# A change to a kernel

A Trainium2 kernel in raw Bass. Each change is traced through the code before it is run; then its result is given, and at the end why.

## The inputs

From the reference program:

~~~python
kernel_name = 'mk_hybrid_d1_jaxref_r8_4b864a'
~~~

The reference program's inputs, by name, type and shape:

~~~text
L0_attn_a_hidden_states: float32 [32, 256, 128]
L0_attn_a_Wq: float32 [128, 128]
L0_attn_a_bq: float32 [128]
L0_attn_a_Wk: float32 [128, 128]
L0_attn_a_bk: float32 [128]
L0_attn_a_Wv: float32 [128, 128]
L0_attn_a_bv: float32 [128]
L0_attn_a_rel_bias: float32 [32, 16]
L0_attn_b_qkv_proj: float32 [384, 128]
L0_attn_b_qkv_bias: float32 [384]
L0_attn_b_out_proj: float32 [128, 128]
L0_attn_b_out_bias: float32 [128]
L0_ffn_sg: float32 [352, 128]
L0_ffn_su: float32 [352, 128]
L0_ffn_sd: float32 [128, 352]
L0_ffn_rg: float32 [7, 352, 128]
L0_ffn_ru: float32 [7, 352, 128]
L0_ffn_rd: float32 [7, 128, 352]
L0_ffn_wr: float32 [7, 128]
L0_ffn_rb: float32 [7]
~~~

## The kernel

This version passes the check below. Parts that the changes do not touch are left out, as marked.

~~~python
import numpy as np
import concourse.bass as bass
from concourse import mybir
F32 = mybir.dt.float32
F32R = mybir.dt.float32r
BF16 = mybir.dt.bfloat16
I32 = mybir.dt.int32
U32 = mybir.dt.uint32
ALU = mybir.AluOpType
ACT = mybir.ActivationFunctionType
AX = mybir.AxisListType
P = 128
BATCH, SEQ, D = 32, 256, 128
HEADS, DH = 16, 8
BUCKETS = 32
ROUTED, INNER = 7, 352
CHUNK = 512
TOK = CHUNK // P
TOKENS = BATCH * SEQ
PASSES = TOKENS // CHUNK
GROUPS = HEADS // 4
UNITS = 2 * HEADS
EPS = 1e-5
MAGIC = float(0x5F3759DF)
# ... lines 25 to 31 stand in the diff
Z_RING, PT_RING, NM_RING = 4, 8, 8
DVE_COPIES = (3, 11, 19, 27)
BLOCK = CHUNK
# ... lines 35 to 41 stand in the diff
HIGH_Q, HIGH_K = (0, 1), (0, 2)
C_ID, C_IOTA = 0, P
C_RANK = C_IOTA + 8
C_IDS = C_RANK + 8
C_TAIL = C_IDS + 2 * 2 * TOK
C_HEAD = C_TAIL + TOK
C_KEPT = C_BEFORE = C_HEAD + 4
C_HOT = C_BEFORE + P
# ... lines 50 to 56 stand in the diff
    c[:, C_ID:C_ID + P] = np.eye(P)
    c[:, C_IOTA:C_IOTA + 8] = np.arange(8)
    c[:, C_RANK:C_RANK + 8] = REGION * np.arange(8)
# ... lines 60 to 79 left out
def block_constants():
    c = np.zeros((1, B_ALL), np.float32)
    e = np.arange(8)
    c[0, B_STEP:B_STEP + 16] = BLOCK * np.arange(16)
    c[0, B_UPTO:B_UPTO + 64] = (e[None, :] <= e[:, None]).reshape(-1)
# ... lines 85 to 90 stand in the diff
        self.kind, self.i = kind, i
        self.g = i if kind == "A" else i + PASSES
        self.first = isinstance(i, int) and i == 0
    def count(self, per, n):
        per = per if isinstance(per, dict) else {"A": per, "B": per}
        before = 0 if self.kind == "A" else PASSES * per["A"]
        return self.i * per[self.kind] + (CREDIT + before + n)
    def before(self, per, n=0):
        return self.count(per, -n)
class Block:
# ... lines 101 to 107 stand in the diff
        self.last = isinstance(i, int) and self.number == BLOCKS - 1
    def next(self):
        return Block(self.kind, self.i, self.k + 1)
    def previous(self):
# ... lines 112 to 120 stand in the diff
    "spread": {"sync": 4.0}, "vcopy": {"pool": 0.5},
    "keep": {"pool": 0.7}, "scores": {"pe": 0.45, "dve": 1.0, "act": 1.0}, "probs": {"pe": 0.6, "act": 0.6, "dve": 0.7},
    "mix": {"pe": 1.0, "dve": 0.45}, "context": {"pe": 0.3, "dve": 0.6, "pool": 0.4},
    "bscores": {"pe": 1.0, "dve": 1.4, "act": 0.65}, "bprobs": {"dve": 0.72}, "bmix": {"pe": 1.7, "dve": 0.6},
    "bturn": {"pe": 0.6, "act": 0.6}, "bout": {"pe": 1.25, "dve": 0.7},
    "begin": {"pool": 0.7}, "stats2": {"dve": 1.8}, "newton2": {"pool": 4.0}, "xn2": {"dve": 1.5}, "rows": {"pool": 1.2},
# ... lines 127 to 132 left out
FLOW = ("pe", "act", "dve", "pool", "sync")
# ... lines 134 to 261 left out
    last = UNITS + (LEAD["A"] if lead else 0)
# ... lines 263 to 287 left out
    return eng in WORK[step]
def order(kind, experts, units, head):
    left = {e: [] for e in FLOW}
    needs, tail = {}, {}
# ... lines 292 to 308 left out
    done, free, out = {}, {e: 0.0 for e in FLOW}, {e: [] for e in FLOW}
# ... lines 310 to 333 left out
def run_passes(engine, name, kind, experts, units, head, before=lambda: None, after=lambda: None):
    def run(steps, this, following, ahead):
        before()
        for group, step, n in steps[name]:
            if group == 0:
                experts(this, step, n)
            elif group == 2:
                head(ahead, step, n)
            elif step in ("scores", "probs") and n >= UNITS:
                units(ahead, step, n - UNITS)
            else:
                units(following, step, n)
        after()
# ... lines 347 to 352 left out
def spread(ap, axis, n):
    ap = ap.unsqueeze(axis)
    shape = list(ap.shape)
    shape[axis] = n
    return ap.broadcast_to(shape)
def program(nc, x, w_qk, b_qk, w_vvo, b_rows, rel, w_shared, w_routed, wd, wr, const, bconst, out):
    def sb(name, shape, dt=F32):
        return nc.alloc_sbuf_tensor(name, shape, dt)
    cst = sb("cst", [P, C_KEPT])
    ident = cst[:, C_ID:C_ID + P]
    bcst = sb("bcst", [1, B_ALL])
    before = sb("before", [P, P], BF16)
# ... lines 365 to 399 left out
    h1F = sb("h1F", [P, TOK, D])
    xo = sb("xo", [P, TOK, D])
    xs = sb("xs", [P, 2, TOK, ROW])
# ... lines 403 to 423 left out
    index = sb("index", [P, 2, TOK], I32)
# ... lines 425 to 428 left out
    needed = sb("needed", [1, 8])
    upto = sb("upto", [1, 8, 8])
    ends = sb("ends", [1, 8])
# ... lines 432 to 448 stand in the diff
    flip = probT[:, 1, 0:P]
    before_raw = probT[:, 1, P:2 * P]
    ws_raw = probT[:, 2:4, 0:INNER]
    BANKS = ("S0", "S1", "T0", "T1", "O", "E0", "E1", "Y")
    bank = {n: nc.alloc_psum_tensor(f"bank_{n}", [P, 512], F32) for n in BANKS}
# ... lines 454 to 457 left out
    x2 = nc.dram_tensor("x2", [TOKENS + BLOCK, D], F32).ap()
    regions = nc.dram_tensor("regions", [ROUTED * REGION + BLOCK, ROW], F32).ap()
    w_parts = nc.dram_tensor("w_parts", [2 * ROUTED, P, 2 * INNER], F32).ap()
    sem = nc.alloc_semaphore
    setup_landed, weights_landed = sem("setup_landed"), sem("weights_landed")
    trev_stored, bias_landed = sem("trev_stored"), sem("bias_landed")
    flipped, bias_ready = sem("flipped"), sem("bias_ready")
    setup_dve, setup_pe, setup_pool, spare_rows = sem("setup_dve"), sem("setup_pe"), sem("setup_pool"), sem("spare_rows")
    ws_landed, ws_cut = sem("ws_landed"), sem("ws_cut")
    raw_landed, part_ready, part_stored = sem("raw_landed"), sem("part_ready"), sem("part_stored")
    x_landed, moments1, rstd1, normed1 = sem("x_landed"), sem("moments1"), sem("rstd1"), sem("normed1")
    turned1, xnT_ready, qk_done, qk_high, qk_out = sem("turned1"), sem("xnT_ready"), sem("qk_done"), sem("qk_high"), sem("qk_out")
    v_done, v_out, v_copied = sem("v_done"), sem("v_out"), sem("v_copied")
    spread_landed = [sem(f"spread_landed_{g}") for g in range(GROUPS)]
    kept, scored, biased, exp_done = sem("kept"), sem("scored"), sem("biased"), sem("exp_done")
    transposed, copied_act, copied_dve = sem("transposed"), sem("copied_act"), sem("copied_dve")
    mixed, oT_ready, context_turned, context_out, h1_part = (
        sem("mixed"), sem("oT_ready"), sem("context_turned"), sem("context_out"), sem("h1_part"))
    b_scored, b_biased, b_exp, b_turned = sem("b_scored"), sem("b_biased"), sem("b_exp"), sem("b_turned")
    b_mixed, b_context, ctx_turned, ctxT_ready, b_outed, h1_done = (
        sem("b_mixed"), sem("b_context"), sem("ctx_turned"), sem("ctxT_ready"), sem("b_outed"), sem("h1_done"))
    h1F_ready, moments2, rstd2, normed2 = sem("h1F_ready"), sem("moments2"), sem("rstd2"), sem("normed2")
    rows_ready, turned2, xf_ready, xh_ready, xl_ready = (
        sem("rows_ready"), sem("turned2"), sem("xf_ready"), sem("xh_ready"), sem("xl_ready"))
    logits_done, lg_ready, gap_ready, e2_ready = sem("logits_done"), sem("lg_ready"), sem("gap_ready"), sem("e2_ready")
    marked, ranked, placed, indexed, tallied, scattered = (
        sem("marked"), sem("ranked"), sem("placed"), sem("indexed"), sem("tallied"), sem("scattered"))
    gate_done, th_ready, a_ready, up_done, h_ready = (
        sem("gate_done"), sem("th_ready"), sem("a_ready"), sem("up_done"), sem("h_ready"))
    down_done, summed, ended, xo_ready, stored = sem("down_done"), sem("summed"), sem("ended"), sem("xo_ready"), sem("stored")
# ... lines 488 to 498 stand in the diff
    CONTEXTS = A_ONLY(2 * GROUPS)
    BY_ACT = A_ONLY(UNITS - len(DVE_COPIES))
    BY_DVE = A_ONLY(len(DVE_COPIES))
    passed = {}
    def alone(eng):
        if eng not in passed:
            passed[eng] = sem(f"passed_{len(passed)}")
        eng.sem_inc(passed[eng], 1)
    def landed(p):
        return (p.i + 1) * 16 if p.kind == "A" else (p.i + 1) * 64 + 16 * PASSES
    def scattered_before(p):
        return CLEARED + p.g * (16 * 2 * TOK)
# ... lines 511 to 514 left out
    def wait_copy(eng, p, n):
        back = [m for m in range(UNITS) if copier(m) == copier(n)]
        upto = sum(m <= n for m in back) if n >= 0 else sum(m <= n + UNITS for m in back) - len(back)
# ... lines 518 to 521 left out
    def copy_probs(eng, copy, done, p, n):
        eng.wait_ge(transposed, p.count(A_ONLY(UNITS), n + 1))
        eng.wait_ge(mixed, p.count(CONTEXTS, (n - PT_RING) // 4 + 1))
        copy(probT[:, n % PT_RING, :], bank[f"T{n % 2}"][:, :]).then_inc(done, 1)
# ... lines 526 to 534 stand in the diff
    with nc.Block() as block:
        @block.sync
        def _(sp):
            sp.sem_inc(stored, 16)
# ... lines 539 to 546 left out
            sp.dma_start(bcst[:, :], bconst).then_inc(setup_landed, 16)
            def load(p):
                sp.wait_ge(normed1, p.before(1))
                sp.wait_ge(kept, p.before(1))
                if p.kind == "A":
                    src = x[bass.ds(p.i * CHUNK, CHUNK), :].rearrange("(t p) d -> p t d", p=P)
# ... lines 553 to 559 stand in the diff
                if step == "load" and not (p.kind == "A" and p.first):
                    load(p)
                elif step == "spread":
# ... lines 563 to 566 left out
                    for c in range(4):
                        for m, (dst, high) in enumerate(((qx, HIGH_Q), (kx, HIGH_K))):
                            src = (qk_hi if c in high else qk_lo)[32 * n:32 * n + 32, m, :]
                            sp.dma_start(dst[c:P:4, n, :].bitcast(F32), src.bitcast(F32)).then_inc(spread_landed[n], 16)
            def experts(p, step, n):
                if step == "raw":
                    sp.wait_ge(part_ready, p.count(A_ONLY(2), 0))
                    sp.dma_start(raw[:, :], w_routed[bass.ds(p.i, 1), :, :].rearrange("a p c -> (a p) c")
                                 ).then_inc(raw_landed, 16)
                elif step == "lay":
                    sp.wait_ge(part_ready, p.count(A_ONLY(2), 2))
                    sp.dma_start(w_parts[bass.ds(p.i, 1), :, :].rearrange("a p c -> (a p) c"),
# ... lines 579 to 586 left out
            sp.dma_start(bc[:, 0:width], bass.AP(b_rows.tensor, b_rows.offset, [[0, P], [1, width]])
                         ).then_inc(weights_landed, 16)
            sp.dma_start(router[:, 0:7], wr).then_inc(weights_landed, 16)
            sp.dma_start(wds[:, :, :], wd[ROUTED]).then_inc(weights_landed, 16)
# ... lines 591 to 594 left out
            skewed = bass.AP(trev_dram.tensor, trev_dram.offset, [[1, P], [512, HEADS], [1, 3 * P]])
            sp.dma_start(bias_a, skewed).then_inc(bias_landed, 16)
            for kind in "AB":
                run_passes(sp, "sync", kind, experts, units, head)
                layer = "AB".index(kind)
                sp.wait_ge(table_ready, layer + 1)
                sp.wait_ge(scattered, CLEARED + (layer + 1) * PASSES * 16 * 2 * TOK)
                sp.wait_ge(part_stored, 16 + 16 * 2 * ROUTED)
                for e in range(ROUTED):
                    at_row = sp.value_load(tails[0:1, e:e + 1], min_val=0, max_val=ROUTED * REGION - BLOCK)
# ... lines 605 to 627 stand in the diff
            for s in (kept, rstd1, rstd2, v_copied, h1_part, h1F_ready, rows_ready, xh_ready, xl_ready, part_ready):
                pool.sem_inc(s, CREDIT)
            steps = [0]
# ... lines 631 to 635 left out
            def then(instruction):
                mark_step(instruction)
                settle()
# ... lines 639 to 642 left out
            def rstd(k, done):
                v, yy, a, b = (rs[:, k, m, :] for m in range(4))
                then(pool.tensor_scalar(v, moments[:, k, :, 1], EPS, None, ALU.add))
                then(pool.tensor_scalar(yy.bitcast(I32), v.bitcast(I32), -0.5, MAGIC, ALU.mult, ALU.add))
                for m in range(NEWTON):
                    then(pool.tensor_tensor(a, yy, yy, ALU.mult))
                    then(pool.tensor_tensor(b, a, v, ALU.mult))
                    then(pool.tensor_scalar(a, b, -0.5, 1.5, ALU.mult, ALU.add))
                    last = pool.tensor_tensor(yy, yy, a, ALU.mult)
                    if m < NEWTON - 1:
                        then(last)
                last.then_inc(done, 1)
            def head(p, step, n):
                if step == "newton1":
                    pool.wait_ge(moments1, p.count(1, 1))
                    pool.wait_ge(normed1, p.before(1))
                    alone(pool)
# ... lines 660 to 675 left out
            def units(p, step, n):
                if step == "keep":
                    pool.wait_ge(x_landed, landed(p))
# ... lines 679 to 685 left out
                elif step == "context":
# ... lines 687 to 691 left out
                    pool.tensor_tensor(dst, dst, ctxt[:, n % 2, :, :], ALU.add).then_inc(h1_part, 1)
            def experts(p, step, n):
# ... lines 694 to 706 left out
                elif step == "rows":
# ... lines 708 to 712 left out
                    pool.tensor_scalar(ids[:, :, :], ids[:, :, :], float(CHUNK if p.kind == "A" else 4 * TOK), None, ALU.add
                                       ).then_inc(rows_ready, 1)
                elif step == "cut2":
                    if n == 0:
                        pool.wait_ge(xf_ready, p.count(1, 1))
                        pool.wait_ge(up_done, p.before(NT))
                        alone(pool)
                        pool.tensor_copy(xh[:, :], xf[:, :]).then_inc(xh_ready, 1)
                    else:
                        pool.wait_ge(xh_ready, p.count(1, 1))
                        alone(pool)
                        pool.tensor_tensor(xl[:, :], xf[:, :], xh[:, :].bitcast(F32), ALU.subtract).then_inc(xl_ready, 1)
                elif step == "scatter":
                    k, t = n // TOK, n % TOK
                    if n == 0:
# ... lines 728 to 730 left out
                        alone(pool)
                    pool.indirect_dma_start(
                        out=regions[:, :], out_offset=bass.IndirectOffsetOnAxis(ap=index[:, k, t:t + 1], axis=0),
                        in_=xs[:, k, t, :], in_offset=None).then_inc(scattered, 16)
                elif step == "part":
                    if n == 0:
                        pool.wait_ge(raw_landed, p.i * 16 + 16)
                        pool.wait_ge(part_stored, p.i * 16 + 16)
                        alone(pool)
                        pool.tensor_copy(part[:, 0, :], raw[:, :]).then_inc(part_ready, 1)
                    else:
                        pool.wait_ge(part_ready, p.count(A_ONLY(2), 1))
                        alone(pool)
                        pool.tensor_tensor(part[:, 1, :], raw[:, :], part[:, 0, :].bitcast(F32), ALU.subtract
# ... lines 745 to 774 stand in the diff
            pool.tensor_tensor(ws[:, :, 1, :], ws_raw, ws[:, :, 0, :].bitcast(F32), ALU.subtract).then_inc(ws_cut, 1)
            pool.wait_ge(weights_landed, 6 * 16)
            for kind in "AB":
                layer = "AB".index(kind)
# ... lines 779 to 784 stand in the diff
        def _(act):
            for s in (exp_done, copied_act, xnT_ready, qk_high, b_exp, ctxT_ready, xf_ready, e2_ready, th_ready, summed,
                      xbh_ready, b_th, y_ready):
                act.sem_inc(s, CREDIT)
            def head(p, step, n):
                half = "AB".index(p.kind)
                if step == "turn1":
                    act.wait_ge(turned1, p.count(1, 1))
                    act.wait_ge(v_done, p.before(1))
                    act.activation(xnT[:, :], bank["E0"][:, :], ACT.Copy).then_inc(xnT_ready, 1)
                elif step == "qk" and p.kind == "A":
# ... lines 796 to 799 left out
                    act.activation(qk_hi[:, n, :], bank[("E1", "E0")[n]][:, :], ACT.Identity, bias=bcol[:, half, n:n + 1]
                                   ).then_inc(qk_high, 1)
                elif step == "qk":
                    act.wait_ge(qk_done, p.count(2, n + 1))
                    act.wait_ge(b_scored, p.before(B_ONLY(GROUPS)))
                    if n == 0:
                        act.activation(qb[:, :], bank["E1"][:, :], ACT.Identity, bias=bcol[:, half, 0:1]).then_inc(qk_out, 1)
                    else:
                        for h in range(4):
                            src = bank["E0"][:, :].rearrange("p (t j m) -> p t j m", t=TOK, j=4)
# ... lines 810 to 828 left out
            def experts(p, step, n):
# ... lines 830 to 837 left out
                elif step == "gate":
                    lo, hi = TILES[n]
                    act.wait_ge(gate_done, p.count(NT, n + 1))
                    act.wait_ge(h_ready, p.count(NT, n - 1))
                    act.activation(th[0:hi - lo, n % 2, :], bank["E0"][0:hi - lo, :], ACT.Tanh, scale=0.5).then_inc(th_ready, 1)
# ... lines 843 to 854 left out
            def gate_of(b, n):
                lo, hi = TILES[n]
# ... lines 857 to 859 left out
                act.activation(th[0:hi - lo, k % 2, :], pair(k)[0][0:hi - lo, :], ACT.Tanh, scale=0.5).then_inc(b_th, 1)
            def high_of(b):
                act.wait_ge(x_turned, b.count(1, 1))
                act.wait_ge(b_up, b.count(NT, -NT))
                act.activation(xbh[b.k % 2][:, :], bank["E0"][:, :], ACT.Copy).then_inc(xbh_ready, 1)
            def sum_of(b):
                act.wait_ge(b_down, b.count(NT, NT))
                act.wait_ge(y_turned, b.count(1, 0))
                act.activation(y[:, :], bank["Y"][:, :], ACT.Copy).then_inc(y_ready, 1)
# ... lines 869 to 890 left out
        def _(dve):
# ... lines 892 to 898 left out
            dve.memset(tail[:, :, :], 0.0).then_inc(setup_dve, 1)
# ... lines 900 to 904 left out
            for half in range(2):
                dve.tensor_scalar(bcol[:, half, 0:1], bcol[:, half, 0:1], SCALE, None, ALU.mult).then_inc(setup_dve, 1)
                dve.tensor_scalar(proj[:, half, 0, :], proj[:, half, 0, :], SCALE, None, ALU.mult).then_inc(setup_dve, 1)
            dve.tensor_scalar(kcol[:, :], cst[:, C_HEAD:C_HEAD + 4], bcol[:, 1, 1:2], None, ALU.mult).then_inc(setup_dve, 1)
# ... lines 909 to 915 left out
            def then(instruction):
                mark_step(instruction)
                settle()
# ... lines 919 to 922 left out
            def moments_of(source, k, done):
# ... lines 924 to 928 left out
                last.then_inc(done, 1)
            def normalise(source, dst, k, done):
# ... lines 931 to 933 left out
                last.then_inc(done, 1)
            def head(p, step, n):
                if step == "stats1":
                    dve.wait_ge(x_landed, landed(p))
# ... lines 938 to 943 left out
                elif step == "qk":
# ... lines 945 to 950 left out
                    dve.scalar_tensor_tensor(out=qk_lo[:, n, :], in0=bank[("E1", "E0")[n]][:, :], scalar=bcol[:, half, n:n + 1],
                                             in1=qk_hi[:, n, :].bitcast(F32), op0=ALU.add, op1=ALU.subtract).then_inc(qk_out, 1)
                elif step == "v":
# ... lines 954 to 956 left out
                    dve.tensor_tensor(vnew[:, :, :], bank["E1"][:, :].rearrange("p (t d) -> p t d", t=TOK),
                                      spread(bc[:, m * P:(m + 1) * P], 1, TOK), ALU.add).then_inc(v_out, 1)
            def units(p, step, n):
# ... lines 960 to 977 left out
                elif step == "context":
# ... lines 979 to 982 left out
                    dve.tensor_tensor(ctxt[:, n % 2, :, :].rearrange("p t (j d) -> p (t j) d", d=DH), o[:, :, 0:DH],
                                      spread(rec[:, 0:8], 2, DH), ALU.mult).then_inc(context_out, 1)
                elif step == "bscores":
# ... lines 986 to 989 left out
                    dve.tensor_tensor(z[:, n, :].rearrange("p (h m) -> p h m", m=32), sc,
                                      spread(maxb[:, n, :], 2, 32), ALU.subtract).then_inc(b_biased, 1)
# ... lines 992 to 995 left out
                elif step == "bmix":
# ... lines 997 to 1000 left out
                    dve.tensor_tensor(ctxb[:, n, :].rearrange("p (h d) -> p h d", d=DH), o[:, :, 0:DH],
                                      spread(rec[:, :], 2, DH), ALU.mult).then_inc(b_context, 1)
                elif step == "bout":
# ... lines 1004 to 1006 left out
                    dve.tensor_tensor(h1[:, :, :], h1[:, :, :], o, ALU.add).then_inc(h1_done, 1)
            def route(p, n):
# ... lines 1009 to 1025 left out
                else:
                    dve.wait_ge(ranked, p.before(1))
                    dve.tensor_tensor(mark[:, :, :], hot2[:, 0, :, :], hot2[:, 1, :, :], ALU.add).then_inc(marked, 1)
            def experts(p, step, n):
# ... lines 1030 to 1045 left out
                elif step == "share":
# ... lines 1047 to 1056 left out
                    else:
# ... lines 1058 to 1060 left out
                        dve.tensor_scalar(xs[:, :, :, D], share[:, 1:3, :], 0.5, None, ALU.mult).then_inc(weighed, 1)
                elif step == "rank":
                    if n == 0:
                        dve.wait_ge(ranked, p.count(1, 1))
                        dve.tensor_tensor(place[:, :, :], bank["Y"][:, 0:8 * TOK].rearrange("p (t e) -> p t e", t=TOK),
                                          spread(cst[:, C_RANK:C_RANK + 8], 1, TOK), ALU.add).then_inc(placed, 1)
# ... lines 1067 to 1079 left out
                    else:
                        settle()
                        dve.tensor_tensor(so_far[:, :], so_far[:, :], in_pass[:, :], ALU.add).then_inc(tallied, 1)
                elif step == "gate":
                    lo, hi = TILES[n]
                    dve.wait_ge(th_ready, p.count(NT, n + 1))
                    a = th[0:hi - lo, n % 2, :]
                    dve.scalar_tensor_tensor(out=a, in0=a, scalar=1.0, in1=bank["E0"][0:hi - lo, :], op0=ALU.add,
                                             op1=ALU.mult).then_inc(a_ready, 1)
                elif step == "up":
                    lo, hi = TILES[n]
# ... lines 1091 to 1093 left out
                    dve.tensor_tensor(hid[0:hi - lo, n, :], th[0:hi - lo, n % 2, :], bank["E1"][0:hi - lo, :], ALU.mult
                                      ).then_inc(h_ready, 1)
                elif step == "end":
# ... lines 1097 to 1099 left out
                    dve.tensor_tensor(xo[:, :, :], bank["Y"][:, :].rearrange("p (t d) -> p t d", t=TOK), h1F[:, :, :], ALU.add
                                      ).then_inc(xo_ready, 1)
            def make_table(layer):
                dve.wait_ge(counted, layer + 1)
                count_afresh()
                then(dve.tensor_copy(found[:, :], bank["Y"][0:1, 0:8]))
                then(dve.tensor_tensor(steps16[:, :, :], spread(found[:, :], 2, 16), spread(bcst[:, B_STEP:B_STEP + 16], 1, 8),
                                       ALU.is_gt))
                then(dve.tensor_reduce(needed[:, :], steps16[:, :, :], AX.X, ALU.add))
                then(dve.tensor_tensor(upto[:, :, :], spread(needed[:, :], 1, 8),
                                       bcst[:, B_UPTO:B_UPTO + 64].rearrange("p (a b) -> p a b", a=8), ALU.mult))
                then(dve.tensor_reduce(ends[:, :], upto[:, :, :], AX.X, ALU.add))
                then(dve.tensor_tensor(past[:, :, :], spread(bcst[:, B_NUMBER:B_NUMBER + BLOCKS], 2, ROUTED),
# ... lines 1113 to 1125 stand in the diff
                dve.tensor_tensor(tails[:, :], found[:, :], bcst[:, B_BASE:B_BASE + 8], ALU.add).then_inc(table_ready, 1)
            def low_of(b):
                dve.wait_ge(xbh_ready, b.count(1, 1))
                dve.wait_ge(b_up, b.count(NT, -NT))
                dve.tensor_tensor(xbl[b.k % 2][:, :], bank["E0"][:, :], xbh[b.k % 2][:, :].bitcast(F32), ALU.subtract
                                  ).then_inc(xbl_ready, 1)
            def tile_of(b, n):
                lo, hi = TILES[n]
                k = NT * b.k + n
                gate, up = pair(k)
                a = th[0:hi - lo, k % 2, :]
                dve.wait_ge(b_th, b.count(NT, n + 1))
                dve.scalar_tensor_tensor(out=a, in0=a, scalar=1.0, in1=gate[0:hi - lo, :], op0=ALU.add, op1=ALU.mult
                                         ).then_inc(b_a, 1)
                dve.wait_ge(b_a, b.count(NT, n + 1))
                dve.wait_ge(b_up, b.count(NT, n + 1))
                dve.wait_ge(b_down, b.count(NT, n + 1 - NT))
# ... lines 1143 to 1151 stand in the diff
                tile_of(b, 0)
                if not b.last:
                    low_of(b.next())
                tile_of(b, 1)
                if not b.opens:
# ... lines 1157 to 1165 left out
        def _(pe):
            for s in (turned1, qk_done, v_done, scored, transposed, mixed, context_turned, b_scored, b_mixed, ctx_turned,
                      b_outed, turned2, logits_done, ranked, gate_done, up_done, down_done, ended, x_turned, b_gate, b_up,
                      b_down, y_turned):
# ... lines 1170 to 1173 left out
            pe.wait_ge(setup_pool, 2)
# ... lines 1175 to 1182 left out
            def turn(name, source, done):
                for t in range(TOK):
                    last = pe.transpose(bank[name][:, t * P:(t + 1) * P], source[:, t, 0:D], ident)
                last.then_inc(done, 1)
# ... lines 1187 to 1210 left out
            def units(p, step, n):
                if step == "scores":
# ... lines 1213 to 1218 left out
                    for t in range(2):
                        lo = b * SEQ + t * P
# ... lines 1221 to 1290 left out
            def experts(p, step, n):
# ... lines 1292 to 1302 left out
                elif step == "rank":
# ... lines 1304 to 1306 left out
                    last = pe.matmul(bank["Y"][:, 0:8 * TOK], ones[:, :], spread(so_far[:, :], 1, TOK), start=False, stop=False)
                    for t in range(TOK - 1):
                        last = pe.matmul(bank["Y"][:, 8 * (t + 1):8 * TOK], ones[:, :], spread(mark[:, t, :], 1, TOK - 1 - t),
                                         start=False, stop=(t == TOK - 2))
                    last.then_inc(ranked, 1)
                elif step == "gate":
                    lo, hi = TILES[n]
# ... lines 1314 to 1318 left out
                    product(bank["E0"][0:hi - lo, :], ws[:, 0, :, :], lo, hi, xh[:, :], xl[:, :]).then_inc(gate_done, 1)
                elif step == "up":
                    lo, hi = TILES[n]
# ... lines 1322 to 1326 left out
                    product(bank["E1"][0:hi - lo, :], ws[:, 1, :, :], lo, hi, xh[:, :], xl[:, :]).then_inc(up_done, 1)
                elif step == "down":
                    pe.wait_ge(h_ready, p.count(NT, NT))
                    pe.wait_ge(placed, p.count(1, 1))
                    for m, (lo, hi) in enumerate(TILES):
                        last = pe.matmul(bank["Y"][:, :], wds[0:hi - lo, m, :], hid[0:hi - lo, m, :], start=(m == 0),
                                         stop=(m == NT - 1))
                    last.then_inc(down_done, 1)
                elif step == "end":
                    pe.wait_ge(summed, p.count(1, 1))
                    for t in range(TOK):
# ... lines 1338 to 1351 stand in the diff
                x_hi, x_lo = xbh[b.k % 2][:, :], xbl[b.k % 2][:, :]
                product(gate[0:hi - lo, :], w[:, 0, :, :], lo, hi, x_hi, x_lo).then_inc(b_gate, 1)
                pe.wait_ge(b_h, b.count(NT, n - 1))
                product(up[0:hi - lo, :], w[:, 1, :, :], lo, hi, x_hi, x_lo).then_inc(b_up, 1)
            def down(b, n):
                lo, hi = TILES[n]
                pe.wait_ge(b_h, b.count(NT, n + 1))
                if n == 0:
                    pe.wait_ge(y_ready, b.count(1, 0))
                pe.matmul(bank["Y"][:, :], wdb[b.k % RING][0:hi - lo, n, :], hid[0:hi - lo, n, :], start=(n == 0),
                          stop=(n == NT - 1)).then_inc(b_down, 1)
            def turn_out(b):
                pe.wait_ge(y_ready, b.count(1, 1))
                pe.wait_ge(y_out, b.count(1, 0))
                for t in range(TOK):
                    last = pe.transpose(bank["E1"][:, t * P:(t + 1) * P], y[:, t * P:(t + 1) * P], ident)
                last.then_inc(y_turned, 1)
            def block_of(b):
                if b.opens:
                    turn_in(b)
                gate_and_up(b, 0)
                if not b.last:
                    turn_in(b.next())
                if not b.opens:
                    down(b.previous(), 2)
                gate_and_up(b, 1)
                if not b.opens:
# ... lines 1379 to 1385 left out
            for kind in "AB":
                layer = "AB".index(kind)
                run_passes(pe, "pe", kind, experts, units, head)
                pe.wait_ge(tallied, CREDIT + PASSES * (layer + 1))
                pe.wait_ge(xo_ready, CREDIT + PASSES * (layer + 1))
# ... lines 1391 to 1421 left out
~~~

## The check

Each version is built for the chip and then run in the instruction-level simulator with its race detector on. The run must end, and the outputs must be finite and agree with the reference within bounds. A version can fail by a data race, a semaphore race, a deadlock, NaN or inf, wrong values, a read of memory that it has not written, or a refusal by the build. The simulator fills memory that was never written with NaN and refuses most reads of bytes that still belong to an earlier tile.

## Change 1, to the kernel above

~~~diff
--- before.py
+++ after.py
@@ -25,7 +25,7 @@
 NEWTON = 3
 FAR = 3.0e38
 CREDIT = 8
-ADDED, CLEARED = 128, 64
+ADDED, CLEARED = 32, 64
 TILES = ((0, P), (P, 2 * P), (2 * P, INNER))
 NT = len(TILES)
 LEAD = {"A": 4, "B": 0}
@@ -35,7 +35,7 @@
 REGION = TOKENS + BLOCK
 BLOCKS = 2 * TOKENS // BLOCK + ROUTED - 1
 ROW = D + 2
-ROUND, RING = 6, 3
+ROUND, RING, ROW_RING, Y_RING = 6, 3, 6, 3
 VW = DH + 1
 SLOTS = 7
 SCALE = float(DH) ** -0.5
@@ -50,7 +50,8 @@
 C_FLIP = C_HOT + 512
 C_ALL = C_FLIP + P
 B_STEP, B_UPTO, B_NUMBER, B_ROWS, B_BASE = 0, 16, 80, 80 + BLOCKS, 80 + 2 * BLOCKS
-B_ALL = B_BASE + 8
+B_PAST = B_BASE + 8
+B_ALL = B_PAST + 4 * BLOCKS
 def constants():
     c = np.zeros((P, C_ALL), np.float32)
     p = np.arange(P)
@@ -85,6 +86,12 @@
     c[0, B_NUMBER:B_NUMBER + BLOCKS] = np.arange(BLOCKS)
     c[0, B_ROWS:B_ROWS + BLOCKS] = BLOCK * np.arange(BLOCKS)
     c[0, B_BASE:B_BASE + 8] = REGION * e
+    for layer in range(2):
+        for back in range(1, 3):
+            for b in range(BLOCKS):
+                r = (b - back) % Y_RING
+                rounds = layer * len(range(r, BLOCKS, Y_RING)) + len(range(r, max(b - back + 1, 0), Y_RING))
+                c[0, B_PAST + (2 * layer + back - 1) * BLOCKS + b] = ADDED + 64 * rounds
     return c
 class Pass:
     def __init__(self, kind, i):
@@ -101,7 +108,6 @@
     def __init__(self, kind, i, k):
         self.layer, self.k = "AB".index(kind), k
         self.number = i * ROUND + k
-        self.turn = i * (ROUND // RING) + k // RING
         self.g = self.number + BLOCKS * self.layer
         self.kind, self.i = kind, i
         self.opens = isinstance(i, int) and self.number == 0
@@ -112,9 +118,10 @@
         return Block(self.kind, self.i, self.k - 1)
     def count(self, per, n):
         return self.g * per + (CREDIT + n)
-    def landed(self, n):
-        full = len(range(self.k % RING, BLOCKS, RING)) * self.layer
-        return self.turn * (16 * n) + 16 * n * (full + 1)
+    def landed(self, ring, n):
+        full = len(range(self.k % ring, BLOCKS, ring)) * self.layer
+        turn = self.i * (ROUND // ring) + self.k // ring
+        return turn * (16 * n) + 16 * n * (full + 1)
 WORK = {
     "load": {"sync": 3.0}, "stats1": {"dve": 1.8}, "newton1": {"pool": 4.0}, "xn1": {"dve": 1.5},
     "turn1": {"pe": 0.6, "act": 0.6}, "qk": {"pe": 0.95, "act": 0.7, "dve": 0.7}, "v": {"pe": 1.25, "dve": 0.7},
@@ -432,17 +439,18 @@
     past = sb("past", [1, BLOCKS, ROUTED])
     gone = sb("gone", [1, BLOCKS, ROUTED])
     expert = sb("expert", [1, 2, BLOCKS])
+    gone_by = sb("gone_by", [1, BLOCKS])
     begins = sb("begins", [1, 2, BLOCKS])
-    table = sb("table", [1, 2, BLOCKS], I32)
+    table = sb("table", [1, 4, BLOCKS], I32)
     tails = sb("tails", [1, 8], I32)
     tail = sb("tail", [P, TOK, ROW])
-    rows = [sb(f"rows{k}", [P, TOK, ROW]) for k in range(3)]
+    rows = [sb(f"rows{k}", [P, TOK, ROW]) for k in range(ROW_RING)]
     wb = [sb(f"wb{k}", [P, 2, 2, INNER], F32R) for k in range(3)]
     wdb = [sb(f"wdb{k}", [P, NT, P]) for k in range(3)]
     xbh = [sb(f"xbh{k}", [P, CHUNK], F32R) for k in range(2)]
     xbl = [sb(f"xbl{k}", [P, CHUNK], F32R) for k in range(2)]
     y = sb("y", [P, CHUNK])
-    yrows = [sb(f"yrows{k}", [P, TOK, D]) for k in range(2)]
+    yrows = [sb(f"yrows{k}", [P, TOK, D]) for k in range(Y_RING)]
     trev = z[0:HEADS, 2, :]
     relb = z[0:BUCKETS, 3, 0:HEADS]
     hot = probT[0:BUCKETS, 0, 0:512]
@@ -488,11 +496,12 @@
     weighed = sem("weighed")
     vstep, pstep = sem("vstep"), sem("pstep")
     counted, table_ready, tail_landed = sem("counted"), sem("table_ready"), sem("tail_landed")
-    row_landed = [sem(f"row_landed_{k}") for k in range(3)]
+    row_landed = [sem(f"row_landed_{k}") for k in range(ROW_RING)]
     w_landed = [sem(f"w_landed_{k}") for k in range(3)]
     x_turned, xbh_ready, xbl_ready = sem("x_turned"), sem("xbh_ready"), sem("xbl_ready")
     b_gate, b_th, b_a, b_up, b_h, b_down = sem("b_gate"), sem("b_th"), sem("b_a"), sem("b_up"), sem("b_h"), sem("b_down")
-    y_ready, y_turned, y_out, added = sem("y_ready"), sem("y_turned"), sem("y_out"), sem("added")
+    y_ready, y_turned, y_out = sem("y_ready"), sem("y_turned"), sem("y_out")
+    added = [sem(f"added_{k}") for k in range(Y_RING)]
     A_ONLY = lambda n: {"A": n, "B": 0}
     B_ONLY = lambda n: {"A": 0, "B": n}
     V_COPIES = {"A": GROUPS, "B": 1}
@@ -526,9 +535,16 @@
     def positions(dram, i, j):
         v = dram[0:TOKENS, :].rearrange("(l c t j) d -> j l c t d", l=BATCH, c=PASSES, t=TOK)[j]
         return v[:, bass.ds(i, 1), :, :].rearrange("l a t d -> l (a t) d")
+    def wait_added(eng, b, back):
+        if not (isinstance(b.g, int) and b.g < back * Y_RING):
+            eng.wait_ge(added[b.k % Y_RING], b.landed(Y_RING, 4) + (ADDED - 64 * back))
+    def all_added(eng, layers):
+        for r in range(Y_RING):
+            eng.wait_ge(added[r], ADDED + 64 * layers * len(range(r, BLOCKS, Y_RING)))
     def blocks(engine, kind, run):
-        run(Block(kind, 0, 0))
-        with engine.Fori(0, (BLOCKS - 2) // ROUND) as i:
+        for k in range(1 + ROUND):
+            run(Block(kind, 0, k))
+        with engine.Fori(1, (BLOCKS - 2) // ROUND) as i:
             for k in range(1, 1 + ROUND):
                 run(Block(kind, i, k))
         run(Block(kind, (BLOCKS - 2) // ROUND, 1))
@@ -553,7 +569,7 @@
                     sp.dma_start(xin[:, :, :], src).then_inc(x_landed, 16)
                     return
                 if p.first:
-                    sp.wait_ge(added, ADDED + 64 * BLOCKS)
+                    all_added(sp, 1)
                 for j in range(4):
                     sp.dma_start(xin[32 * j:32 * j + 32, :, :], positions(x2, p.i, j)).then_inc(x_landed, 16)
             def head(p, step, n):
@@ -605,23 +621,33 @@
                     sp.dma_start(regions[bass.ds(at_row, BLOCK), :].rearrange("(p t) d -> p t d", t=TOK), tail[:, :, :]
                                  ).then_inc(tail_landed, 16)
                 sp.wait_ge(tail_landed, 16 * ROUTED * (layer + 1))
-                def fetch(b):
-                    r = b.k % 3
-                    sp.wait_ge(x_turned, b.count(1, -2))
-                    sp.wait_ge(y_out, b.count(1, -2))
-                    if not (b.opens and b.layer == 0):
-                        sp.wait_ge(added, b.g * 64 + (ADDED - 128))
-                    e = sp.value_load(table[0:1, 0, bass.ds(b.number, 1)], min_val=0, max_val=ROUTED - 1)
+                def fetch_rows(b):
+                    r = b.k % ROW_RING
+                    wait_added(sp, b, ROW_RING // Y_RING)
+                    alone(sp)
+                    sp.wait_ge(x_turned, b.count(1, 1 - ROW_RING))
+                    sp.wait_ge(y_out, b.count(1, 1 - ROW_RING))
+                    alone(sp)
                     row = sp.value_load(table[0:1, 1, bass.ds(b.number, 1)], min_val=0, max_val=ROUTED * REGION)
                     sp.dma_start(rows[r][:, :, :], regions[bass.ds(row, BLOCK), :].rearrange("(p t) d -> p t d", t=TOK)
                                  ).then_inc(row_landed[r], 16)
+                def fetch_weights(b):
+                    r = b.k % RING
                     sp.wait_ge(b_down, b.count(NT, -2 * NT))
+                    alone(sp)
+                    e = sp.value_load(table[0:1, 0, bass.ds(b.number, 1)], min_val=0, max_val=ROUTED - 1)
                     sp.dma_start(wb[r][:, :, :, :].rearrange("p u s c -> p u (s c)").bitcast(F32),
                                  w_parts[bass.ds(e * 2, 2), :, :].rearrange("u p c -> p u c")).then_inc(w_landed[r], 16)
                     sp.dma_start(wdb[r][:, :, :].rearrange("p n h -> p (n h)"),
                                  wd[bass.ds(e, 1), :, :, :].rearrange("a p n h -> (a p) (n h)")).then_inc(w_landed[r], 16)
+                def fetch(b):
+                    if b.opens:
+                        fetch_rows(b)
+                    if not b.last:
+                        fetch_rows(b.next())
+                    fetch_weights(b)
                 blocks(sp, kind, fetch)
-            sp.wait_ge(added, ADDED + 64 * 2 * BLOCKS)
+            all_added(sp, 2)
             sp.wait_ge(stored, 16 * (1 + PASSES + 4 * PASSES))
         @block.gpsimd
         def _(pool):
@@ -745,30 +771,34 @@
                                            ).then_inc(part_ready, 1)
             def add(b):
                 pool.wait_ge(y_out, b.count(1, 1))
-                pool.wait_ge(added, b.g * 64 + ADDED)
                 alone(pool)
+                for back in range(1, 3):
+                    past_it = pool.value_load(table[0:1, 1 + back, bass.ds(b.number, 1)], min_val=ADDED,
+                                              max_val=ADDED + 64 * 2 * BLOCKS)
+                    pool.wait_ge(added[(b.k - back) % Y_RING], past_it)
+                    alone(pool)
                 dram = x2 if b.layer == 0 else out
                 for t in range(TOK):
                     pool.indirect_dma_start(
-                        out=dram, out_offset=bass.IndirectOffsetOnAxis(ap=rows[b.k % RING][:, t, D + 1:D + 2].bitcast(I32), axis=0),
-                        in_=yrows[b.k % 2][:, t, :], in_offset=None, compute_op=ALU.add).then_inc(added, 16)
+                        out=dram, out_offset=bass.IndirectOffsetOnAxis(ap=rows[b.k % ROW_RING][:, t, D + 1:D + 2].bitcast(I32), axis=0),
+                        in_=yrows[b.k % Y_RING][:, t, :], in_offset=None, compute_op=ALU.add).then_inc(added[b.k % Y_RING], 16)
             pool.wait_ge(setup_landed, 6 * 16)
             pool.wait_ge(setup_dve, 6)
             pool.tensor_copy(tail[:, :, D + 1:D + 2].bitcast(I32), cst[:, C_TAIL:C_TAIL + TOK].unsqueeze(2)).then_inc(setup_pool, 1)
             pool.memset(ones[:, :], 1.0).then_inc(setup_pool, 1)
             pool.wait_ge(setup_pool, 2)
             pool.tensor_scalar(index[:, 0, :], tail[:, :, D + 1].bitcast(I32), float(ROUTED * REGION - TOKENS), None, ALU.add
-                               ).then_inc(spare_rows, 1)
-            pool.wait_ge(spare_rows, 1)
+                               ).then_inc(setup_pool, 1)
+            pool.wait_ge(setup_pool, 3)
             for t in range(TOK):
                 pool.indirect_dma_start(
                     out=regions[:, :], out_offset=bass.IndirectOffsetOnAxis(ap=index[:, 0, t:t + 1], axis=0),
                     in_=tail[:, t, :], in_offset=None).then_inc(scattered, 16)
-            for dram in (x2, out):
-                for t in range(TOK):
-                    pool.indirect_dma_start(
-                        out=dram, out_offset=bass.IndirectOffsetOnAxis(ap=tail[:, t, D + 1:D + 2].bitcast(I32), axis=0),
-                        in_=tail[:, t, 0:D], in_offset=None).then_inc(added, 16)
+            for n, done in enumerate(added + added + [spare_rows, spare_rows]):
+                t = n % TOK
+                pool.indirect_dma_start(
+                    out=(x2, out)[n // TOK], out_offset=bass.IndirectOffsetOnAxis(ap=tail[:, t, D + 1:D + 2].bitcast(I32), axis=0),
+                    in_=tail[:, t, 0:D], in_offset=None).then_inc(done, 16)
             pool.wait_ge(ws_landed, 16)
             pool.tensor_copy(ws[:, :, 0, :], ws_raw).then_inc(ws_cut, 1)
             pool.wait_ge(ws_cut, 1)
@@ -779,6 +809,9 @@
                 first_id = C_IDS + layer * 2 * TOK
                 pool.tensor_copy(ids[:, :, :], cst[:, first_id:first_id + 2 * TOK].rearrange("p (k t) -> p k t", k=2))
                 run_passes(pool, "pool", kind, experts, units, head, count_afresh, settle)
+                pool.wait_ge(spare_rows, 32)
+                for r in range(Y_RING):
+                    pool.wait_ge(added[r], ADDED)
                 pool.wait_ge(stored, 16 * (1 + PASSES) if kind == "A" else 16 * (1 + PASSES + 4 * PASSES))
                 blocks(pool, kind, add)
         @block.scalar
@@ -1113,13 +1146,26 @@
                                        spread(ends[:, 0:ROUTED], 1, BLOCKS), ALU.is_ge))
                 then(dve.tensor_tensor(gone[:, :, :], past[:, :, :], spread(needed[:, 0:ROUTED], 1, BLOCKS), ALU.mult))
                 then(dve.tensor_reduce(expert[:, 0, :], past[:, :, :], AX.X, ALU.add))
-                then(dve.tensor_reduce(begins[:, 0, :], gone[:, :, :], AX.X, ALU.add))
-                then(dve.scalar_tensor_tensor(out=begins[:, 1, :], in0=begins[:, 0, :], scalar=-float(BLOCK),
+                then(dve.tensor_reduce(gone_by[:, :], gone[:, :, :], AX.X, ALU.add))
+                then(dve.scalar_tensor_tensor(out=begins[:, 1, :], in0=gone_by[:, :], scalar=-float(BLOCK),
                                               in1=bcst[:, B_ROWS:B_ROWS + BLOCKS], op0=ALU.mult, op1=ALU.add))
                 then(dve.scalar_tensor_tensor(out=begins[:, 0, :], in0=expert[:, 0, :], scalar=float(REGION),
                                               in1=begins[:, 1, :], op0=ALU.mult, op1=ALU.add))
                 then(dve.tensor_scalar(expert[:, 1, :], expert[:, 0, :], float(ROUTED - 1), None, ALU.min))
                 then(dve.tensor_scalar(begins[:, 1, :], begins[:, 0, :], float(ROUTED * REGION), None, ALU.min))
+                then(dve.scalar_tensor_tensor(out=gone_by[:, :], in0=expert[:, 0, :], scalar=float(ROUTED), in1=gone_by[:, :],
+                                              op0=ALU.is_lt, op1=ALU.mult))
+                then(dve.scalar_tensor_tensor(out=begins[:, 0, :], in0=expert[:, 0, :], scalar=float(ROUTED),
+                                              in1=bcst[:, B_NUMBER:B_NUMBER + BLOCKS], op0=ALU.is_ge, op1=ALU.mult))
+                then(dve.tensor_tensor(gone_by[:, :], gone_by[:, :], begins[:, 0, :], ALU.add))
+                for back in range(1, 3):
+                    lo = B_PAST + (2 * layer + back - 1) * BLOCKS
+                    number = bcst[:, B_NUMBER:B_NUMBER + BLOCKS]
+                    then(dve.scalar_tensor_tensor(out=begins[:, 0, :], in0=gone_by[:, :], scalar=float(back - 1), in1=number,
+                                                  op0=ALU.add, op1=ALU.is_lt))
+                    then(dve.scalar_tensor_tensor(out=begins[:, 0, :], in0=begins[:, 0, :], scalar=-64.0,
+                                                  in1=bcst[:, lo:lo + BLOCKS], op0=ALU.mult, op1=ALU.add))
+                    then(dve.tensor_copy(table[:, 1 + back, :], begins[:, 0, :]))
                 then(dve.tensor_copy(table[:, 0, :], expert[:, 1, :]))
                 then(dve.tensor_copy(table[:, 1, :], begins[:, 1, :]))
                 then(dve.memset(so_far[:, :], 0.0))
@@ -1143,9 +1189,9 @@
                 dve.tensor_tensor(hid[0:hi - lo, n, :], a, up[0:hi - lo, :], ALU.mult).then_inc(b_h, 1)
             def rows_of(b):
                 dve.wait_ge(y_turned, b.count(1, 1))
-                dve.wait_ge(added, b.g * 64 + (ADDED - 64))
-                dve.tensor_tensor(yrows[b.k % 2][:, :, :], bank["E1"][:, :].rearrange("p (t d) -> p t d", t=TOK),
-                                  spread(rows[b.k % RING][:, :, D], 2, D), ALU.mult).then_inc(y_out, 1)
+                wait_added(dve, b, 1)
+                dve.tensor_tensor(yrows[b.k % Y_RING][:, :, :], bank["E1"][:, :].rearrange("p (t d) -> p t d", t=TOK),
+                                  spread(rows[b.k % ROW_RING][:, :, D], 2, D), ALU.mult).then_inc(y_out, 1)
             def block_of(b):
                 if b.opens:
                     low_of(b)
@@ -1338,14 +1384,14 @@
                         last = pe.transpose(bank["Y"][:, t * P:(t + 1) * P], total[:, t * P:(t + 1) * P], ident)
                     last.then_inc(ended, 1)
             def turn_in(b):
-                pe.wait_ge(row_landed[b.k % RING], b.landed(1))
+                pe.wait_ge(row_landed[b.k % ROW_RING], b.landed(ROW_RING, 1))
                 pe.wait_ge(xbl_ready, b.count(1, 0))
-                turn("E0", rows[b.k % RING], x_turned)
+                turn("E0", rows[b.k % ROW_RING], x_turned)
             def gate_and_up(b, n):
                 lo, hi = TILES[n]
                 gate, up = pair(NT * b.k + n)
                 if n == 0:
-                    pe.wait_ge(w_landed[b.k % RING], b.landed(2))
+                    pe.wait_ge(w_landed[b.k % RING], b.landed(RING, 2))
                     pe.wait_ge(xbl_ready, b.count(1, 1))
                 pe.wait_ge(b_a, b.count(NT, n - 1))
                 w = wb[b.k % RING]
~~~

### Trace

1. The diff in order.
   - ADDED goes 128 to 32. ROW_RING=6 and Y_RING=3 are new. B_PAST adds 4*38 constants.
   - `turn` moves into `landed(ring, n)`.
   - SBUF: `gone_by` is new, `table` has 4 rows, `rows` has 6 slots, `yrows` has 3.
   - Semaphores: six `row_landed`, three `added`.
   - `wait_added` and `all_added` are new, and `blocks` peels blocks 0..6.
   - SP: `fetch` is split into rows, one block ahead, and weights.
   - Pool: `add` waits on loaded values, the clears are redistributed, and `spare_rows` changes meaning.
   - DVE: `make_table` computes table rows 2 and 3. `rows_of` and PE `turn_in` use the new rings, and `gate_and_up` passes `RING` to `landed`.

2. Block numbering. BLOCKS = 32+7-1 = 38 and (BLOCKS-2)//6 = 6. The peeled runs give numbers 0..6, `Fori(1, 6)` with k=1..6 gives 7..36, and the tail call gives 37. Each number occurs once. `b.next()` at k=7 has number 6i+7, so slot 7%6=1 matches. `previous()` at k=0 gives slot 0 of number 6i. The numbering holds.

3. `landed`. For ring 3, turn = 2i + k//3, which is number//3. For ring 6, turn = i + k//6. Number 7 in ring 6 as (0,7) gives turn 1 and as (1,1) also gives 1, so PE waits for 32 on slot 1. In layer B, slot 0 of ring 6 starts after len(range(0,38,6)) = 7 fills, so number 0 waits for 16*8. The weights with n=2 count 32 per fill. All agree with what SP issues.

4. Clears. `added + added + [spare_rows, spare_rows]` is 8 DMAs. n=0..3 go to x2 and n=4..7 to out, with t=n%4. Each `added[r]` gets 2*16 = 32 = ADDED, and `spare_rows` gets 32. Pool waits for all four before the first `add`, so the clears precede the accumulates. The former `spare_rows` increment is now `setup_pool` 3, issued after the wait for 2, so PE's wait for 2 keeps its meaning.

5. Is `yrows` rewritten early? `rows_of` waits `landed(3,4)+32-64`. Number 3 waits for 32+64 on slot 0, which means block 0 is fully added. Numbers 0..2 of layer A skip the wait on a slot never read. In layer B, number 0 waits for 32+64*13, covering number 36, the last of 13 users. The four DMAs of a slot are all counted before the slot's next four can start, so no other increments can meet the value.

6. Is `rows` refilled early? `fetch_rows(6)` has turn 2: 192+32-128 = 96, so block 0's adds are complete. `x_turned` g+3 = 9 and `y_out` 9 mean block 0 was turned and read (CREDIT 8 plus 1). A middle trip, number 20: turn 6, 448-96 = 352 = 32+64*5; slot 2's users 2,5,8,11,14 are five, so block 14 is complete. Layer B number 0 waits only for 32+64*12, which omits number 36, the slot's previous user. The line that closes this is `all_added(sp, 1)` in the first B load on SP: 13, 13 and 12 rounds, all 38 blocks.

7. Can SP deadlock? Before weights of b it waits for rows of b+1, hence the add of b-5. That block's output needs blocks up to about b-3. SP has already fetched weights through b-1 and rows through b. Weights of b need `b_down` through b-3. PE's early `turn_in(b.next())` is served because rows b+1 come before weights b. Block 0 fetches rows 0 and 1, then weights 0. The last block skips the next. No cycle appears.

8. Do concurrent adds hit one token? The Trainium skill's DMA page says an accumulate reads and later writes, and an overlapping one can be lost. A token's rows appear at most once per expert, so only blocks of one expert may overlap. At most b, b-1 and b-2 are in flight, because `yrows` of b needs b-3 finished.

9. The table. `gone_by` is the sum of past experts' blocks, the current expert's first block. For exhausted blocks (expert 7) it is zeroed by `is_lt` and replaced by number. The flag is `gone_by + (back-1) < number`, equivalent to b-back >= first. With an expert starting at 5: b=5 has flags 0,0 and waits for 4 and 3; b=6 has back1 flag 1, back2 flag 0, and waits for 4; b=7 has both flags 1. Exhausted blocks, which share spare rows, have flag 0 and are serial. A partly filled block's tail rows carry distinct spare indices and lie in the expert's last block; the next expert waits.

10. Values. The base for back=1, b=1 is 32+64*1 on slot 0; the flag lowers it to 32, still `min_val=ADDED`. For b=0, r=(-1)%3=2 and rounds is 0, so 32, with the flag false. b=1, back=2: 0+1<1 is false, so never -32. Layer B adds 13, 13 or 12. The largest stays below ADDED+64*76. A lowered value was already reached before `rows_of(b-back)`, so that wait passes.

11. Temporaries in `make_table`. `begins[:, 0]` is reused only after `begins[:, 1]` took its minimum, and `gone_by` is changed only after the row start used it. `expert[:, 0]` stays intact. Every step but the last goes through `then`, which settles. Small integers are exact in fp32, and table rows 2 and 3 exist.

12. Pool's table read. It follows `y_out` for b, incremented by DVE after the table steps. Could the layer B table overwrite it under a read? `counted` follows the B passes, which need Pool's `rstd` and `rows`, issued after Pool's layer A adds. Ordered.

13. DRAM accumulates of two blocks are now in flight on one tensor. Four indirect accumulates within a block already went unordered on disjoint rows; the new pair is disjoint by step 9. `rows` and `yrows` as sources are covered by steps 5 and 6.

14. Resources. Growth is 3*2080 + 2048 + 608 + 304 + 152 = 9352 bytes per partition. The total cannot be formed, as many allocations are left out. Semaphores grow by five or six on a list near a hundred. More `value_load` calls use registers; the Trainium skill does not give that limit.

15. Forecast. No fault was found. The riskiest access is the overlapping accumulate of adjacent blocks, closed by `pool.wait_ge(added[(b.k - back) % Y_RING], past_it)` with the table of step 9. The remaining risk is space or registers at build, and how indirect accumulates are judged.

Verdict before the run: it passes the check (chance of passing: 80 in 100).

### Result

The version passed the check.

## Why change 1 passed

A near version failed with a data race:

~~~text
RaceCondition: Single-core race (core 0)
READ(x2) without proper synchronization with prior op WRITE(x2) that updates added_2 to 752, but this READ only waited on added_2 >= 736. Both are SDMA packets (numbered per (queue, engine) ring, over the whole run, in the order their producers registered them): prior is packet #280 on SWDGE queue 0 (qPoolDynamic) engine 0; current is packet #284 on SWDGE queue 0 (qPoolDynamic) engine 0: same ring (engine 0), but no packet from #280 up to (not including) #284 carries DMB, and a bit on the later packet itself orders nothing before it. Remedy: DMB on the earlier packet (or one between them) if t [cut]
[cut]
~~~

From that version to this one (the hunks that bear on the fault; 3 others are left out):

~~~diff
--- before.py
+++ after.py
@@ -1150,4 +1154,9 @@
                 then(dve.tensor_scalar(expert[:, 1, :], expert[:, 0, :], float(ROUTED - 1), None, ALU.min))
                 then(dve.tensor_scalar(begins[:, 1, :], begins[:, 0, :], float(ROUTED * REGION), None, ALU.min))
+                then(dve.scalar_tensor_tensor(out=gone_by[:, :], in0=expert[:, 0, :], scalar=float(ROUTED), in1=gone_by[:, :],
+                                              op0=ALU.is_lt, op1=ALU.mult))
+                then(dve.scalar_tensor_tensor(out=begins[:, 0, :], in0=expert[:, 0, :], scalar=float(ROUTED),
+                                              in1=bcst[:, B_NUMBER:B_NUMBER + BLOCKS], op0=ALU.is_ge, op1=ALU.mult))
+                then(dve.tensor_tensor(gone_by[:, :], gone_by[:, :], begins[:, 0, :], ALU.add))
                 for back in range(1, 3):
                     lo = B_PAST + (2 * layer + back - 1) * BLOCKS
~~~

The pass depends on Pool's loaded thresholds letting two blocks' accumulates overlap only where their rows differ. The easiest place to break this is the exhausted blocks (expert 7). They all read the same spare block at `ROUTED*REGION`, so they accumulate into the same spare rows of `x2`.

The guarding lines are the two `scalar_tensor_tensor` steps with `ALU.is_lt` and `ALU.is_ge`, and the `tensor_tensor` that adds their results. Together they set `gone_by` to `number` for such blocks. `gone_by + (back-1) < number` is then false, so the full threshold stands.

The near version lacks those lines. There `gone_by` stays at the sum of all needed blocks, so later exhausted blocks pass as same-expert neighbours and get 64 less.

The message fits. `added_2` at 736 is 32+64*11, and 752 is the first DMA of the twelfth round, which belongs to block 35. For block 36, back 1, the base is 32+64*12 = 800, lowered to 736. The reader is likely block 36's first add, four packets later; block 37, back 2, would load 736 too.

The deciding rule comes from the message and the skill's DMA page: an accumulate must be ordered after an earlier one on the same bytes, here by waiting for its full semaphore count. The moved waits and `alone` calls do not change this threshold; no run isolates them.

On a chip. No chip run of this version is shown, and a pass in the simulator leaves that open.

The trace in hindsight. The forecast was right. Step 9 decided it: exhausted blocks "share spare rows, have flag 0 and are serial", which is exactly what the near version lost. Steps 8 and 10 supply the rest: three blocks at most in flight, and a lowered threshold that is already met.

The recount gives 96, 352, 800 and 864 for the waits of steps 5 and 6, and 9352 bytes in step 14.

Step 14 rested on left-out allocations and a guessed semaphore total, and step 12 partly on lines around `counted` that are not printed. The result settles the open doubts for the build and simulator: space, registers, and acceptance of overlapping accumulates on disjoint rows.

To carry over. When a change lets accumulating DMAs of neighbouring blocks overlap on the ground that their rows differ, work out the computed wait threshold for padding blocks too, since those may all target the same spare rows.
